# A change to a kernel

A Trainium2 kernel in Tile. Each change is traced through the code before it is run; then its result is given, and at the end why.

## The inputs

From the reference program:

~~~python
kernel_name = 'mk_flamingo_gated_d1_seqx_r4_b375f2'
~~~

The reference program's inputs, by name, type and shape:

~~~text
x: float32 [4, 512, 512]
ctx_1024: float32 [4, 512, 256]
g_xattn: float32 [1]
g_ffn: float32 [1]
L0_xattn_in_proj_w: float32 [512, 256]
L0_xattn_conv_w: float32 [512, 4]
L0_xattn_conv_b: float32 [512]
L0_xattn_x_proj_w: float32 [48, 512]
L0_xattn_dt_proj_w: float32 [512, 16]
L0_xattn_dt_proj_b: float32 [512]
L0_xattn_A_log: float32 [512, 16]
L0_xattn_D: float32 [512]
L0_ffn_W1: float32 [7, 512, 512]
L0_ffn_Wg: float32 [7, 512, 512]
L0_ffn_W2: float32 [7, 512, 512]
L0_ffn_Ws1: float32 [512, 512]
L0_ffn_Wsg: float32 [512, 512]
L0_ffn_Ws2: float32 [512, 512]
L0_ffn_gate_w: float32 [512, 7]
L0_ffn_gate_b: float32 [7]
L0_ffn_biases: float32 [7]
~~~

## The kernel

This version passes the check below. Lines that stand in the diff are not repeated here, as marked.

~~~python
from contextlib import ExitStack
import concourse.bass as bass
import concourse.tile as tile
from concourse import mybir
from concourse.bass import ts
from concourse.masks import make_identity
from concourse._compat import with_exitstack
F32 = mybir.dt.float32
AF = mybir.ActivationFunctionType
ALU = mybir.AluOpType
AX = mybir.AxisListType
PSUM = bass.MemoryType.PSUM
DRAM = bass.MemoryType.DRAM
P = 128
NS = 16
DR = 16
DCONV = 4
NE = 7
TOPK = 3
EPS = 1e-5
NG = 2
I32 = mybir.dt.int32
CW, CB, DTB, DD, AL = 0, 4, 5, 6, 7
NPAR = 7 + NS
@with_exitstack
def gated_ssm_moe(
    ctx: ExitStack,
    tc: tile.TileContext,
    x: bass.AP,
    ctxT: bass.AP,
    g: bass.AP,
    in_wT: bass.AP,
    par: bass.AP,
    x_wT: bass.AP,
    dt_wT: bass.AP,
    w1: bass.AP,
    wg: bass.AP,
    w2: bass.AP,
    ws1: bass.AP,
    wsg: bass.AP,
    ws2: bass.AP,
    gate_w: bass.AP,
    gate_bb: bass.AP,
    out: bass.AP,
):
    nc = tc.nc
    B, L, D = x.shape
    NC = D // P
    NK = ctxT.shape[1] // P
    NX = DR + 2 * NS
    NFULL = L * TOPK // P + 1
    NSLOT = (L * TOPK + NE * (P - 1)) // P
    const = ctx.enter_context(tc.tile_pool(name="const", bufs=1))
    one = ctx.enter_context(tc.tile_pool(name="one", bufs=1))
    two = ctx.enter_context(tc.tile_pool(name="two", bufs=2))
    store = ctx.enter_context(tc.tile_pool(name="store", bufs=1, space=DRAM))
    wpool = ctx.enter_context(tc.tile_pool(name="weights", bufs=2))
    small = ctx.enter_context(tc.tile_pool(name="small", bufs=2))
    dram = ctx.enter_context(tc.tile_pool(name="dram", bufs=2, space=DRAM))
    ps_h = ctx.enter_context(tc.tile_pool(name="ps_h", bufs=1, space=PSUM))
    ps_o = ctx.enter_context(tc.tile_pool(name="ps_o", bufs=1, space=PSUM))
# ... lines 62 to 69 stand in the diff
    nc.sync.dma_start(x_w, x_wT.rearrange("(c p) k -> p c k", p=P))
    dt_w = const.tile([DR, D], F32, tag="dt_w", name="dt_w")
# ... lines 72 to 83 stand in the diff
        nc.gpsimd.memset(tie[:, e, 0:e], 1.0)
    before = const.tile([P, P], F32, tag="before", name="before")
    nc.gpsimd.memset(before, 1.0)
    nc.gpsimd.affine_select(
        before, before, pattern=[[1, P]], compare_op=ALU.is_gt, fill=0.0, base=0, channel_multiplier=-1
    )
    every = const.tile([P, P], F32, tag="every", name="every")
    nc.gpsimd.memset(every, 1.0)
    full_at = const.tile([P, NC], F32, tag="full_at", name="full_at")
    nc.gpsimd.iota(full_at, pattern=[[P, NC]], base=0, channel_multiplier=0,
                   allow_small_or_imprecise_dtypes=True)
    slot_no = const.tile([P, NSLOT], F32, tag="slot_no", name="slot_no")
    nc.gpsimd.iota(slot_no, pattern=[[1, NSLOT]], base=0, channel_multiplier=0,
                   allow_small_or_imprecise_dtypes=True)
# ... lines 98 to 271 stand in the diff
        bj = bp.unsqueeze(2).to_broadcast(full)
        be = bp.unsqueeze(3).to_broadcast(full)
        nc.vector.tensor_tensor(gt, bj, be, ALU.is_gt)
        nc.vector.tensor_tensor(eq, bj, be, ALU.is_equal)
        nc.vector.tensor_tensor(eq, eq, tie.unsqueeze(1).to_broadcast(full), ALU.mult)
# ... lines 277 to 296 stand in the diff
        nc.vector.tensor_tensor(
            filled,
            off[:, NC, :].unsqueeze(2).to_broadcast([P, NE, NC]),
            full_at.unsqueeze(1).to_broadcast([P, NE, NC]),
            ALU.is_gt,
        )
        tiles = tile_("tiles", [NE])
        nc.vector.tensor_reduce(tiles, filled, AX.X, ALU.add)
        upto = tile_("upto", [NE])
        nc.vector.tensor_tensor_scan(upto, every[:, 0:NE], tiles, 0.0, ALU.mult, ALU.add)
        nc.vector.tensor_tensor(tiles, upto, tiles, ALU.subtract)
        pos = tile_("pos", [NC, NE])
        nc.vector.tensor_tensor(pos, pc[:, 0], off[:, 0:NC, :], ALU.add)
# ... lines 310 to 333 stand in the diff
            slot_no.unsqueeze(2).to_broadcast([P, NSLOT, NE]),
            upto.unsqueeze(1).to_broadcast([P, NSLOT, NE]),
            ALU.is_ge,
        )
        expert = tile_("expert", [NSLOT])
        nc.vector.tensor_reduce(expert, past, AX.X, ALU.add)
# ... lines 340 to 473 stand in the diff
    import concourse.tile as _tile
    from concourse import mybir as _mybir
    from concourse.bass_utils import run_bass_kernel_spmd as _run
    a = {k: _np.asarray(v) for k, v in inputs.items()}
    pre = "L0_xattn_"
    nch = a[pre + "D"].shape[0]
    col = lambda v: v.reshape(nch, -1)
    par = _np.concatenate(
        [col(a[pre + k]) for k in ("conv_w", "conv_b", "dt_proj_b", "D", "A_log")], axis=1
    )
    par = par.reshape(nch // P, P, NPAR).transpose(1, 0, 2)
    f = "L0_ffn_"
    ins = [
        ("x", a["x"]),
        ("ctxT", a["ctx_1024"].transpose(0, 2, 1)),
        ("g", _np.stack([a["g_xattn"], a["g_ffn"]], axis=1)),
        ("in_wT", a[pre + "in_proj_w"].T),
        ("par", par),
        ("x_wT", a[pre + "x_proj_w"].T),
        ("dt_wT", a[pre + "dt_proj_w"].T),
        ("w1", a[f + "W1"]), ("wg", a[f + "Wg"]), ("w2", a[f + "W2"]),
        ("ws1", a[f + "Ws1"]), ("wsg", a[f + "Wsg"]), ("ws2", a[f + "Ws2"]),
        ("gate_w", a[f + "gate_w"]),
        ("gate_bb", _np.concatenate([a[f + "gate_b"], a[f + "biases"]])[None, :]),
    ]
    nc = _bacc.Bacc("TRN2", target_bir_lowering=False, num_devices=1)
    arrays, args = {}, []
    for name, v in ins:
        v = _np.ascontiguousarray(v)
        arrays[f"in_{name}_dram"] = v
        args.append(
            nc.dram_tensor(f"in_{name}_dram", v.shape, _mybir.dt.from_np(v.dtype), kind="ExternalInput").ap()
        )
    args.append(nc.dram_tensor("out_0_dram", a["x"].shape, _mybir.dt.float32, kind="ExternalOutput").ap())
    with _tile.TileContext(nc) as tc:
        gated_ssm_moe(tc, *args)
    r = _run(nc, [arrays], core_ids=[0])
    return r.results[0]["out_0_dram"]
~~~

## The check

Each version is built for the chip and then run in the instruction-level simulator with its race detector on. The run must end, and the outputs must be finite and agree with the reference within bounds. A version can fail by a data race, a semaphore race, a deadlock, NaN or inf, wrong values, a read of memory that it has not written, or a refusal by the build. The simulator fills memory that was never written with NaN and refuses most reads of bytes that still belong to an earlier tile. Tile gives a tile its slot at its first write; tiles of one tag take their slots in the order in which the code first writes them, while other ready work may be reordered; a deadlock over slots is found when the kernel is built.

## Change 1, to the kernel above

~~~diff
--- before.py
+++ after.py
@@ -62,8 +62,18 @@
     ps_t = ctx.enter_context(tc.tile_pool(name="ps_t", bufs=2, space=PSUM))
     ps_s = ctx.enter_context(tc.tile_pool(name="ps_s", bufs=1, space=PSUM))
     ps_a = ctx.enter_context(tc.tile_pool(name="ps_a", bufs=2, space=PSUM))
+    ctx.enter_context(tc.manual_schedule())
     in_w = const.tile([P, NK, D], F32, tag="in_w", name="in_w")
     nc.sync.dma_start(in_w, in_wT.rearrange("(k p) e -> p k e", p=P))
+    def load_ctx(b):
+        cT = one.tile([P, NK, L], F32, tag="cT", name=f"cT_{b}")
+        nc.sync.dma_start(cT, ctxT[b].rearrange("(k p) l -> p k l", p=P))
+        return cT
+    def load_x(b):
+        xx = two.tile([P, NC, D], F32, tag="xx", name=f"xx_{b}")
+        nc.sync.dma_start(xx, x[b].rearrange("(c p) d -> p c d", p=P))
+        return xx
+    ctxs, xxs = {0: load_ctx(0)}, {}
     pr = const.tile([P, NC, NPAR], F32, tag="pr", name="pr")
     nc.sync.dma_start(pr, par)
     x_w = const.tile([P, NC, NX], F32, tag="x_w", name="x_w")
@@ -72,12 +82,18 @@
     nc.sync.dma_start(dt_w, dt_wT)
     gs = const.tile([P, 2], F32, tag="gs", name="gs")
     nc.sync.dma_start(gs, g.to_broadcast([P, 2]))
+    xxs[0] = load_x(0)
     gw = const.tile([P, NC, NE], F32, tag="gw", name="gw")
-    gbb = const.tile([P, 2, NE], F32, tag="gbb", name="gbb")
+    nc.sync.dma_start(gw, gate_w.rearrange("(c p) e -> p c e", p=P))
+    gb = const.tile([NE, 1], F32, tag="gb", name="gb")
+    nc.sync.dma_start(gb, gate_bb[:, 0:NE].rearrange("o e -> e o"))
+    bias = const.tile([P, NE], F32, tag="bias", name="bias")
+    nc.sync.dma_start(bias, gate_bb[:, NE : 2 * NE].to_broadcast([P, NE]))
+    between = const.tile([P, 1], F32, tag="between", name="between")
+    mhalf = const.tile([P, NC], F32, tag="mhalf", name="mhalf")
+    nc.gpsimd.memset(mhalf, -0.5)
     ident = const.tile([P, P], F32, tag="ident", name="ident")
     make_identity(nc, ident)
-    mhalf = const.tile([P, NC], F32, tag="mhalf", name="mhalf")
-    nc.gpsimd.memset(mhalf, -0.5)
     tie = const.tile([P, NE, NE], F32, tag="tie", name="tie")
     nc.gpsimd.memset(tie, 0.0)
     for e in range(1, NE):
@@ -98,174 +114,192 @@
     choice = const.tile([P, TOPK], F32, tag="choice", name="choice")
     nc.gpsimd.iota(choice, pattern=[[1, TOPK]], base=0, channel_multiplier=0,
                    allow_small_or_imprecise_dtypes=True)
-    xs = store.tile([NSLOT * P, D], F32, tag="xs", name="xs")
+    xs = [store.tile([NSLOT * P, D], F32, tag=f"xs{k}", name=f"xs{k}") for k in range(2)]
     ys = store.tile([NSLOT * P, D], F32, tag="ys", name="ys")
     empty = two.tile([P, D], F32, tag="xn", bufs=NC, name="empty")
     nc.gpsimd.memset(empty, 0.0)
-    nc.scalar.dma_start(
-        xs.rearrange("(i p) d -> p i d", p=P), empty.unsqueeze(1).to_broadcast([P, NSLOT, D])
-    )
-    nc.scalar.dma_start(
-        ys[NFULL * P :, :].rearrange("(i p) d -> p i d", p=P),
-        empty.unsqueeze(1).to_broadcast([P, NSLOT - NFULL, D]),
-    )
+    def clear():
+        for dst, n in ((xs[0], 0), (ys, NFULL), (xs[1], 0)):
+            nc.sync.dma_start(
+                dst[n * P :, :].rearrange("(i p) d -> p i d", p=P),
+                empty.unsqueeze(1).to_broadcast([P, NSLOT - n, D]),
+            )
     tg = const.tile([P, 2], F32, tag="tg", name="tg")
     nc.scalar.activation(tg, gs, AF.Tanh)
     a_neg = const.tile([P, NC, NS], F32, tag="a_neg", name="a_neg")
     nc.scalar.activation(a_neg, pr[:, :, AL : AL + NS], AF.Exp)
-    nc.vector.tensor_scalar(a_neg, a_neg, -1.0, None, ALU.mult)
-    def norm_stats(xx, what):
-        st = small.tile([P, NC, 6], F32, tag="st", name=f"st_{what}")
-        mv = small.tile([P, NC, 2], F32, tag=f"mv{what[0]}", name=f"mv_{what}")
-        for c in range(NC):
-            nc.vector.bn_stats(st[:, c, :], xx[:, c, :])
-            nc.vector.bn_aggr(mv[:, c, :], st[:, c, :])
+    def stats(st, mv, xx, c):
+        nc.vector.bn_stats(st[:, c, :], xx[:, c, :])
+        nc.vector.bn_aggr(mv[:, c, :], st[:, c, :])
+    def row_scale(mv, what):
         ve = small.tile([P, NC], F32, tag="ve", name=f"ve_{what}")
         nc.vector.tensor_scalar(ve, mv[:, :, 1], EPS, None, ALU.add)
         rstd = small.tile([P, NC], F32, tag=f"rstd{what[0]}", name=f"rstd_{what}")
         nc.gpsimd.tensor_tensor(rstd, ve, mhalf, ALU.pow)
-        return mv, rstd
-    def load(b):
-        cT = one.tile([P, NK, L], F32, tag="cT", name=f"cT_{b}")
-        nc.sync.dma_start(cT, ctxT[b].rearrange("(k p) l -> p k l", p=P))
-        xx = two.tile([P, NC, D], F32, tag="xx", name=f"xx_{b}")
-        nc.sync.dma_start(xx, x[b].rearrange("(c p) d -> p c d", p=P))
-        return cT, xx
-    def ssm(b, cT, xx, done):
-        mv, rstd = norm_stats(xx, f"z_{b}")
-        nmr = small.tile([P, NC], F32, tag="nmr", name=f"nmr_{b}")
+        nmr = small.tile([P, NC], F32, tag=f"nmr{what[0]}", name=f"nmr_{what}")
         nc.vector.scalar_tensor_tensor(nmr, mv[:, :, 0], -1.0, rstd, ALU.mult, ALU.mult)
+        return rstd, nmr
+    state = {}
+    def pre(b):
+        cT = ctxs.pop(b)
         u = one.tile([P, NC, L], F32, tag="u", name=f"u_{b}")
+        xcs = []
+        def silu(c):
+            nc.scalar.activation(u[:, c, :], xcs[c], AF.Silu)
         for c in range(NC):
-            pin = ps_s.tile([P, L], F32, tag="s", name=f"pin_{b}_{c}")
+            pin = spare(f"pin_{b}_{c}")
             for k in range(NK):
                 nc.tensor.matmul(pin, in_w[:, k, ts(c, P)], cT[:, k, :], start=(k == 0), stop=(k == NK - 1))
-            xp = two.tile([P, L + DCONV - 1], F32, tag="xp", name=f"xp_{b}_{c}")
-            nc.gpsimd.memset(xp[:, 0 : DCONV - 1], 0.0)
-            nc.scalar.copy(xp[:, DCONV - 1 :], pin)
             xc = two.tile([P, L], F32, tag="t", bufs=3, name=f"xc_{b}_{c}")
+            xcs.append(xc)
             last = CW + DCONV - 1
-            nc.vector.tensor_scalar(
-                xc, xp[:, DCONV - 1 :], pr[:, c, last : last + 1], pr[:, c, CB : CB + 1], ALU.mult, ALU.add
+            nc.scalar.activation(
+                xc, pin, AF.Identity, bias=pr[:, c, CB : CB + 1], scale=pr[:, c, last : last + 1]
             )
-            for k in range(DCONV - 1):
+            for k in range(1, DCONV):
                 nc.vector.scalar_tensor_tensor(
-                    xc, xp[:, k : k + L], pr[:, c, CW + k : CW + k + 1], xc, ALU.mult, ALU.add
+                    xc[:, k:], pin[:, 0 : L - k], pr[:, c, last - k : last - k + 1], xc[:, k:],
+                    ALU.mult, ALU.add,
                 )
-            nc.scalar.activation(u[:, c, :], xc, AF.Silu)
-            yield
-        pxd = ps_s.tile([P, L], F32, tag="s", name=f"pxd_{b}")
+            if c > 0:
+                silu(c - 1)
+            yield 2.3
+        silu(NC - 1)
+        pxd = spare(f"pxd_{b}")
         for c in range(NC):
             nc.tensor.matmul(pxd[:NX, :], x_w[:, c, :], u[:, c, :], start=(c == 0), stop=(c == NC - 1))
         xd = one.tile([NX, L], F32, tag="xd", name=f"xd_{b}")
         nc.scalar.copy(xd, pxd[:NX, :])
         rows = dram.tile([2, NS, L], F32, tag="rows", name=f"rows_{b}")
         nc.sync.dma_start(rows.rearrange("k n l -> (k n) l"), xd[DR:NX, :])
+        bcs = {0: load_bc(b, rows, 0), NG: load_bc(b, rows, NG)}
+        yield 2.0
         delta = one.tile([P, NC, L], F32, tag="delta", name=f"delta_{b}")
         y = one.tile([P, NC, L], F32, tag="y", name=f"y_{b}")
         z = [two.tile([P, NG, L], F32, tag="h", name=f"z_{b}_{i}") for i in range(NC // NG)]
         for c in range(NC):
-            pdt = ps_s.tile([P, L], F32, tag="s", name=f"pdt_{b}_{c}")
+            pdt = spare(f"pdt_{b}_{c}")
             nc.tensor.matmul(pdt, dt_w[:, ts(c, P)], xd[0:DR, :], start=True, stop=True)
-            nc.vector.tensor_scalar(delta[:, c, :], pdt, pr[:, c, DTB : DTB + 1], None, ALU.add)
-            zc = z[c // NG][:, c % NG, :]
-            nc.vector.scalar_tensor_tensor(zc, delta[:, c, :], -1.0, delta[:, c, :], ALU.mult, ALU.min)
-            nc.scalar.activation(zc, zc, AF.Exp)
-        yield
+            dtb = pr[:, c, DTB : DTB + 1]
+            nc.scalar.activation(z[c // NG][:, c % NG, :], pdt, AF.Abs, bias=dtb)
+            nc.scalar.activation(delta[:, c, :], pdt, AF.Relu, bias=dtb)
+            yield 1.0
+        for i in range(NC // NG):
+            nc.scalar.activation(z[i], z[i], AF.Exp, scale=-1.0)
+        yield 1.5
         for i in range(NC // NG):
             nc.scalar.activation(y[:, i * NG : (i + 1) * NG, :], z[i], AF.Ln, bias=1.0)
+        yield 1.0
         for c in range(NC):
             zc = z[c // NG][:, c % NG, :]
             wm = two.tile([P, L], F32, tag="t", bufs=3, name=f"wm_{b}_{c}")
-            nc.vector.tensor_scalar(wm, zc, 1.0, -1.0, ALU.add, ALU.add)
-            nc.vector.tensor_tensor(wm, zc, wm, ALU.subtract)
-            nc.vector.tensor_tensor(wm, wm, y[:, c, :], ALU.add)
-            nc.vector.scalar_tensor_tensor(delta[:, c, :], delta[:, c, :], 0.0, wm, ALU.max, ALU.add)
-            nc.vector.tensor_scalar(y[:, c, :], u[:, c, :], pr[:, c, DD : DD + 1], None, ALU.mult)
+            nc.vector.tensor_scalar(wm, zc, 1.0, None, ALU.add)
+            nc.vector.scalar_tensor_tensor(wm, wm, 1.0, zc, ALU.subtract, ALU.subtract)
+            nc.vector.tensor_tensor(wm, y[:, c, :], wm, ALU.subtract)
+            nc.vector.tensor_tensor(delta[:, c, :], delta[:, c, :], wm, ALU.add)
+            nc.scalar.activation(y[:, c, :], u[:, c, :], AF.Copy, scale=pr[:, c, DD : DD + 1])
             nc.vector.tensor_tensor(u[:, c, :], u[:, c, :], delta[:, c, :], ALU.mult)
-            yield
-        before_it = None
-        def in_turn(inst):
-            nonlocal before_it
-            if before_it is not None:
-                tc.add_manual_dep(
-                    inst.ins, before_it.ins.name,
-                    mybir.DependencyInfo(mybir.DependencyClass.NoSync, mybir.DependencyReason.DATA),
-                )
-            before_it = inst
+            yield 3.0
+        state[b] = u, delta, y, rows, bcs
+    def load_bc(b, rows, g0):
+        bc = two.tile([P, 2, NG, L], F32, tag="bc", name=f"bc_{b}_{g0}")
+        nc.sync.dma_start(bc, rows[:, g0 : g0 + NG, :].partition_broadcast(P))
+        return bc
+    def loop(b):
+        u, delta, y, rows, bcs = state[b]
+        szs, gates = [], []
         for g0 in range(0, NS, NG):
-            bc = two.tile([P, 2, NG, L], F32, tag="bc", name=f"bc_{b}_{g0}")
-            nc.sync.dma_start(bc, rows[:, g0 : g0 + NG, :].partition_broadcast(P))
+            bc = bcs.pop(g0)
             for c in range(NC):
                 who = f"{b}_{g0}_{c}"
                 h = two.tile([P, NG, L], F32, tag="h", name=f"h_{who}")
                 nc.gpsimd.tensor_tensor(
                     h, bc[:, 0], u[:, c, :].unsqueeze(1).to_broadcast([P, NG, L]), ALU.mult
                 )
+                if g0 + NG == NS and c > 0:
+                    gates.append((y[:, c - 1, :], szs[c - 1]))
+                    nc.gpsimd.tensor_tensor(y[:, c - 1, :], y[:, c - 1, :], szs[c - 1], ALU.mult)
                 for j in range(NG):
                     da = ps_a.tile([P, L], F32, tag="da", name=f"da_{who}_{j}")
                     nc.scalar.activation(
                         da, delta[:, c, :], AF.Exp, scale=a_neg[:, c, g0 + j : g0 + j + 1]
                     )
-                    in_turn(nc.vector.tensor_tensor_scan(h[:, j, :], da, h[:, j, :], 0.0, ALU.mult, ALU.add))
-                in_turn(nc.vector.tensor_tensor(h, h, bc[:, 1], ALU.mult))
+                    nc.vector.tensor_tensor_scan(h[:, j, :], da, h[:, j, :], 0.0, ALU.mult, ALU.add)
+                nc.vector.tensor_tensor(h, h, bc[:, 1], ALU.mult)
                 for j in range(NG):
-                    in_turn(nc.vector.tensor_tensor(y[:, c, :], y[:, c, :], h[:, j, :], ALU.add))
-                yield
-        for c in range(NC):
-            sz = two.tile([P, L], F32, tag="t", bufs=3, name=f"sz_{b}_{c}")
-            nc.scalar.activation(
-                sz, xx[:, c, :], AF.Silu, bias=nmr[:, c : c + 1], scale=rstd[:, c : c + 1]
-            )
-            nc.gpsimd.tensor_tensor(y[:, c, :], y[:, c, :], sz, ALU.mult)
-        yield
+                    nc.vector.tensor_tensor(y[:, c, :], y[:, c, :], h[:, j, :], ALU.add)
+                yield 5.0
+                if g0 == 8 and c == 0 and b + 1 < B:
+                    ctxs[b + 1] = load_ctx(b + 1)
+                if g0 == 10:
+                    if c == 0:
+                        st = small.tile([P, NC, 6], F32, tag="st", name=f"st_z_{b}")
+                        mv = small.tile([P, NC, 2], F32, tag="mvz", name=f"mv_z_{b}")
+                    stats(st, mv, xxs[b], c)
+                    if c == NC - 1:
+                        rstd, nmr = row_scale(mv, f"z_{b}")
+                if g0 == 12 and c == NC - 1:
+                    for k in range(NC):
+                        sz = two.tile([P, L], F32, tag="xn", bufs=NC, name=f"sz_{b}_{k}")
+                        szs.append(sz)
+                        nc.scalar.activation(
+                            sz, xxs[b][:, k, :], AF.Silu, bias=nmr[:, k : k + 1], scale=rstd[:, k : k + 1]
+                        )
+            if g0 + 2 * NG < NS:
+                bcs[g0 + 2 * NG] = load_bc(b, rows, g0 + 2 * NG)
+        nc.gpsimd.tensor_tensor(y[:, NC - 1, :], y[:, NC - 1, :], szs[NC - 1], ALU.mult)
+        state[b] = y
+    def post(b):
+        y, xx = state.pop(b), xxs[b]
+        st = small.tile([P, NC, 6], F32, tag="st", name=f"st_f_{b}")
+        mv = small.tile([P, NC, 2], F32, tag="mvf", name=f"mv_f_{b}")
         for t in range(NC):
-            pt = ps_s.tile([P, D], F32, tag="s", name=f"pt_{b}_{t}")
+            pt = spare(f"pt_{b}_{t}")
             for c in range(NC):
                 nc.tensor.transpose(pt[:, ts(c, P)], y[:, c, ts(t, P)], ident)
             nc.vector.scalar_tensor_tensor(xx[:, t, :], pt, tg[:, 0:1], xx[:, t, :], ALU.mult, ALU.add)
-        yield
-        mv2, rstd2 = norm_stats(xx, f"f_{b}")
+            stats(st, mv, xx, t)
+            yield 2.0
+        rstd, nmr = row_scale(mv, f"f_{b}")
         xnT = one.tile([P, NC, L], F32, tag="xnT", name=f"xnT_{b}")
         xns = []
         for t in range(NC):
             xn = two.tile([P, D], F32, tag="xn", bufs=NC, name=f"xn_{b}_{t}")
             xns.append(xn)
-            nc.vector.tensor_scalar(
-                xn, xx[:, t, :], mv2[:, t, 0:1], rstd2[:, t : t + 1], ALU.subtract, ALU.mult
+            nc.scalar.activation(
+                xn, xx[:, t, :], AF.Identity, bias=nmr[:, t : t + 1], scale=rstd[:, t : t + 1]
             )
-            pn = ps_s.tile([P, NC, P], F32, tag="s", name=f"pn_{b}_{t}")
+            pn = spare(f"pn_{b}_{t}").rearrange("p (c q) -> p c q", c=NC)
             for c in range(NC):
                 nc.tensor.transpose(pn[:, c, :], xn[:, ts(c, P)], ident)
             nc.scalar.copy(xnT[:, :, ts(t, P)], pn)
-            yield
-        done.append((xx, xnT, xns))
-    STEPS = 3 * NC + 1 + NC * NS // NG + 2
-    def route(b, xnT):
-        pg = ps_s.tile([P, NC, NE], F32, tag="s", name=f"pg_{b}")
+            yield 2.0
+        pl = spare(f"pl_{b}")
+        for c in range(NC):
+            nc.tensor.matmul(pl[:NE, :], gw[:, c, :], xnT[:, c, :], start=(c == 0), stop=(c == NC - 1))
+        lg = two.tile([P, L], F32, tag="t", bufs=3, name=f"lg_{b}")
+        nc.scalar.activation(lg[:NE, :], pl[:NE, :], AF.Identity, bias=gb)
+        yield 4.0
+        pg = spare(f"pg_{b}")[:, 0 : NC * NE].rearrange("p (t e) -> p t e", t=NC)
         for t in range(NC):
-            for c in range(NC):
-                nc.tensor.matmul(
-                    pg[:, t, :], xnT[:, c, ts(t, P)], gw[:, c, :], start=(c == 0), stop=(c == NC - 1)
-                )
+            nc.tensor.transpose(pg[:, t, :], lg[:NE, ts(t, P)], ident[:NE, :NE])
         def tile_(name, shape):
             return small.tile([P, *shape], F32, tag=name, name=f"{name}_{b}")
         def over_t(ap):
             return ap.unsqueeze(1).to_broadcast([P, NC, NE])
         def over_e(ap):
             return ap.unsqueeze(2).to_broadcast([P, NC, NE])
+        s = tile_("s", [NC])
+        nc.vector.tensor_reduce(s, pg, AX.X, ALU.max)
         pb = tile_("pb", [NC, NE])
-        nc.vector.tensor_tensor(pb, pg, over_t(gbb[:, 0, :]), ALU.add)
-        s = tile_("s", [NC])
-        nc.vector.tensor_reduce(s, pb, AX.X, ALU.max)
-        nc.vector.tensor_tensor(pb, pb, over_e(s), ALU.subtract)
+        nc.vector.tensor_tensor(pb, pg, over_e(s), ALU.subtract)
         nc.scalar.activation(pb, pb, AF.Exp)
         s2 = tile_("s2", [NC])
         nc.vector.tensor_reduce(s2, pb, AX.X, ALU.add)
         nc.vector.reciprocal(s2, s2)
         nc.vector.tensor_tensor(pb, pb, over_e(s2), ALU.mult)
         bp = tile_("bp", [NC, NE])
-        nc.vector.tensor_tensor(bp, pb, over_t(gbb[:, 1, :]), ALU.add)
+        nc.vector.tensor_tensor(bp, pb, over_t(bias), ALU.add)
         gt = tile_("gt", [NC, NE, NE])
         eq = tile_("eq", [NC, NE, NE])
         full = [P, NC, NE, NE]
@@ -277,20 +311,34 @@
         nc.vector.tensor_tensor(gt, gt, eq, ALU.add)
         rank = tile_("rank", [NC, NE])
         nc.vector.tensor_reduce(rank, gt, AX.X, ALU.add)
+        sel = tile_("sel", [NC, NE])
+        nc.vector.tensor_scalar(sel, rank, TOPK - 0.5, None, ALU.is_lt)
+        pc = spare(f"pc_{b}")[:, 0 : 2 * NC * NE].rearrange("p (k t e) -> p k t e", k=2, t=NC)
+        nc.tensor.matmul(pc[:, 0], before, sel, start=True, stop=True)
+        nc.tensor.matmul(pc[:, 1], every, sel, start=True, stop=True)
         we = tile_("we", [NC, NE])
-        nc.vector.scalar_tensor_tensor(we, rank, TOPK - 0.5, pb, ALU.is_lt, ALU.mult)
+        nc.vector.tensor_tensor(we, sel, pb, ALU.mult)
         s3 = tile_("s3", [NC])
         nc.vector.tensor_reduce(s3, we, AX.X, ALU.add)
         nc.vector.reciprocal(s3, s3)
         nc.vector.tensor_scalar(s3, s3, tg[:, 1:2], None, ALU.mult)
         nc.vector.tensor_tensor(we, we, over_e(s3), ALU.mult)
-        sel = tile_("sel", [NC, NE])
-        nc.vector.tensor_scalar(sel, rank, TOPK - 0.5, None, ALU.is_lt)
-        pc = ps_s.tile([P, 2, NC, NE], F32, tag="s", name=f"pc_{b}")
-        nc.tensor.matmul(pc[:, 0], before, sel, start=True, stop=True)
-        nc.tensor.matmul(pc[:, 1], every, sel, start=True, stop=True)
+        chosen = [P, NC, TOPK, NE]
+        eqk = tile_("eqk", [NC, TOPK, NE])
+        for t in range(NC):
+            nc.vector.tensor_tensor(
+                eqk[:, t],
+                rank[:, t, :].unsqueeze(1).to_broadcast([P, TOPK, NE]),
+                choice.unsqueeze(2).to_broadcast([P, TOPK, NE]),
+                ALU.is_equal,
+            )
+        pk = tile_("pk", [NC, TOPK, NE])
+        nc.vector.tensor_tensor(pk, eqk, we.unsqueeze(2).to_broadcast(chosen), ALU.mult)
+        wk = tile_("wk", [NC, TOPK])
+        nc.vector.tensor_reduce(wk, pk, AX.X, ALU.add)
         off = tile_("off", [NC + 1, NE])
         nc.vector.memset(off[:, 0, :], 0.0)
+        yield 7.0
         for t in range(NC):
             nc.vector.tensor_tensor(off[:, t + 1, :], off[:, t, :], pc[:, 1, t, :], ALU.add)
         filled = tile_("filled", [NE, NC])
@@ -310,24 +358,20 @@
         nc.vector.scalar_tensor_tensor(
             pos, tiles.unsqueeze(1).to_broadcast([P, NC, NE]), float(P), pos, ALU.mult, ALU.add
         )
-        chosen = [P, NC, TOPK, NE]
-        eqk = tile_("eqk", [NC, TOPK, NE])
-        for t in range(NC):
-            nc.vector.tensor_tensor(
-                eqk[:, t],
-                rank[:, t, :].unsqueeze(1).to_broadcast([P, TOPK, NE]),
-                choice.unsqueeze(2).to_broadcast([P, TOPK, NE]),
-                ALU.is_equal,
-            )
         pk = tile_("pk", [NC, TOPK, NE])
         nc.vector.tensor_tensor(pk, eqk, pos.unsqueeze(2).to_broadcast(chosen), ALU.mult)
         posk = tile_("posk", [NC, TOPK])
         nc.vector.tensor_reduce(posk, pk, AX.X, ALU.add)
         place = small.tile([P, NC, TOPK], I32, tag="place", name=f"place_{b}")
         nc.vector.tensor_copy(place, posk)
-        nc.vector.tensor_tensor(pk, eqk, we.unsqueeze(2).to_broadcast(chosen), ALU.mult)
-        wk = tile_("wk", [NC, TOPK])
-        nc.vector.tensor_reduce(wk, pk, AX.X, ALU.add)
+        for t in range(NC):
+            for k in range(TOPK):
+                put = nc.gpsimd.indirect_dma_start(
+                    xs[b % 2], bass.IndirectOffsetOnAxis(ap=place[:, t, k : k + 1], axis=0), xns[t], None
+                )
+                tc.declare_no_dep(put.ins, group=f"put_{b}", reason="places are all different")
+                tc.add_to_no_dep_group(f"put_{b}", put.ins)
+                nc.gpsimd.memset(between, 0.0)
         past = tile_("past", [NSLOT, NE])
         nc.vector.tensor_tensor(
             past,
@@ -340,134 +384,265 @@
         table = small.tile([P, NSLOT + 1], I32, tag="table", name=f"table_{b}")
         nc.vector.tensor_scalar(table[:, 0:NSLOT], expert, NE - 1.0, None, ALU.min)
         nc.vector.tensor_copy(table[:, NSLOT : NSLOT + 1], upto[:, NE - 1 : NE])
-        return place, wk, table
-    def gather_tokens(b, xns, place):
-        for t in range(NC):
-            for k in range(TOPK):
-                nc.gpsimd.indirect_dma_start(
-                    xs, bass.IndirectOffsetOnAxis(ap=place[:, t, k : k + 1], axis=0), xns[t], None
-                )
-    def load_expert(what, s1, sg, s2):
-        got = []
-        for tag, src in (("w1", s1), ("wg", sg), ("w2", s2)):
-            t = wpool.tile([P, NC, D], F32, tag=tag, name=f"{tag}_{what}")
-            nc.sync.dma_start(t, src)
-            got.append(t)
-        return got
-    def shared(b, xnT, xx, tick):
-        t1, tgw, t2 = load_expert(f"s{b}", *(w.rearrange("(c p) h -> p c h", p=P) for w in (ws1, wsg, ws2)))
-        hT = one.tile([P, NC, L], F32, tag="hTs", name=f"hTs_{b}")
-        for hc in range(NC):
-            p1 = ps_h.tile([P, L], F32, tag="p1", name=f"p1s_{b}_{hc}")
-            for c in range(NC):
-                nc.tensor.matmul(p1, t1[:, c, ts(hc, P)], xnT[:, c, :], start=(c == 0), stop=(c == NC - 1))
-            p2 = ps_h.tile([P, L], F32, tag="p2", name=f"p2s_{b}_{hc}")
-            for c in range(NC):
-                nc.tensor.matmul(p2, tgw[:, c, ts(hc, P)], xnT[:, c, :], start=(c == 0), stop=(c == NC - 1))
-            sg = two.tile([P, L], F32, tag="sg", name=f"sgs_{b}_{hc}")
-            nc.scalar.activation(sg, p1, AF.Silu)
-            nc.vector.tensor_tensor(hT[:, hc, :], sg, p2, ALU.mult)
-            tick()
-        for t in range(NC):
-            po = ps_o.tile([P, D], F32, tag="po", name=f"pos_{b}_{t}")
-            for hc in range(NC):
-                nc.tensor.matmul(po, hT[:, hc, ts(t, P)], t2[:, hc, :], start=(hc == 0), stop=(hc == NC - 1))
-            nc.vector.scalar_tensor_tensor(xx[:, t, :], po, tg[:, 1:2], xx[:, t, :], ALU.mult, ALU.add)
-    def turned(src, what):
-        pt = ps_t.tile([P, NC, P], F32, tag="pt", name=f"pt_{what}")
-        for c in range(NC):
-            nc.tensor.transpose(pt[:, c, :], src[:, ts(c, P)], ident)
-        t = two.tile([P, NC, P], F32, tag="turned", bufs=4, name=f"turned_{what}")
-        nc.scalar.copy(t, pt)
-        return t
-    def tile_in(b, i, table):
-        what = f"{b}_{i}"
+        yield 4.0
+        ready[b] = xnT, place, wk, table
+    ready = {}
+    front = True
+    n_spare = 0
+    def spare(name):
+        nonlocal n_spare
+        n_spare += 1
+        if front:
+            pool, tag = ((ps_s, "s"), (ps_h, "p1"), (ps_t, "pt"), (ps_h, "p2"), (ps_t, "pt"), (ps_o, "po"))[n_spare % 6]
+            return pool.tile([P, L], F32, tag=tag, name=name)
+        return ps_s.tile([P, L], F32, tag="s", name=name)
+    class Weights:
+        def __init__(self, what, src):
+            self.what, self.src, self.t = what, src, {}
+        def load(self, k, into=None):
+            t = into or wpool.tile([P, NC, D], F32, tag=f"w{k}", name=f"w{k}_{self.what}")
+            nc.sync.dma_start(t, self.src(k))
+            self.t[k] = t
+    def shared_weights(b):
+        return Weights(f"s{b}", lambda k: (ws1, wsg, ws2)[k].rearrange("(c p) h -> p c h", p=P))
+    def tile_weights(b, i, table):
         e = nc.values_load(
             table[0:1, i : i + 1], engines=[mybir.EngineType.SP], min_val=0, max_val=NE - 1,
             skip_runtime_bounds_check_because="a count of comparisons, cut off at NE - 1",
         )
-        xt = two.tile([P, D], F32, tag="xt", name=f"xt_{what}")
-        nc.sync.dma_start(xt, xs[ts(i, P), :])
-        t1, tgw, t2 = load_expert(
-            what, *(w[bass.ds(e, 1)].rearrange("o (c p) h -> p (o c) h", p=P) for w in (w1, wg, w2))
+        return Weights(
+            f"{b}_{i}", lambda k: (w1, wg, w2)[k][bass.ds(e, 1)].rearrange("o (c p) h -> p (o c) h", p=P)
         )
-        xT = turned(xt, f"x_{what}")
-        p1 = ps_h.tile([P, D], F32, tag="p1", name=f"p1_{what}")
+    def turn(src, what):
+        pt = ps_t.tile([P, NC, P], F32, tag="pt", name=f"pt_{what}")
         for c in range(NC):
-            nc.tensor.matmul(p1, xT[:, c, :], t1[:, c, :], start=(c == 0), stop=(c == NC - 1))
-        p2 = ps_h.tile([P, D], F32, tag="p2", name=f"p2_{what}")
+            nc.tensor.transpose(pt[:, c, :], src[:, ts(c, P)], ident)
+        return pt
+    def turned(pt, what):
+        t = two.tile([P, NC, P], F32, tag="turned", bufs=3, name=f"turned_{what}")
+        nc.scalar.copy(t, pt)
+        return t
+    def mm(pool, tag, name, lhs, rhs):
+        p = pool.tile([P, D], F32, tag=tag, name=name)
         for c in range(NC):
-            nc.tensor.matmul(p2, xT[:, c, :], tgw[:, c, :], start=(c == 0), stop=(c == NC - 1))
-        h = two.tile([P, D], F32, tag="sg", name=f"sg_{what}")
-        nc.scalar.activation(h, p1, AF.Silu)
-        nc.vector.tensor_tensor(h, h, p2, ALU.mult)
-        return b, i, h, t2
-    def tile_out(b, i, h, t2):
-        what = f"{b}_{i}"
-        hT = turned(h, f"h_{what}")
-        po = ps_o.tile([P, D], F32, tag="po", name=f"po_{what}")
-        for c in range(NC):
-            nc.tensor.matmul(po, hT[:, c, :], t2[:, c, :], start=(c == 0), stop=(c == NC - 1))
-        yo = two.tile([P, D], F32, tag="yo", name=f"yo_{what}")
-        nc.scalar.copy(yo, po)
-        nc.sync.dma_start(ys[ts(i, P), :], yo)
-    def rest(b, i, table, n):
+            nc.tensor.matmul(p, lhs(c), rhs(c), start=(c == 0), stop=(c == NC - 1))
+        return p
+    def rows_in(b, i):
+        xt = two.tile([P, D], F32, tag="xt", name=f"xt_{b}_{i}")
+        nc.sync.dma_start(xt, xs[b % 2][ts(i, P), :])
+        return xt
+    def rest(b, i, table, n, into):
         with tc.If(n > i):
-            tile_out(*tile_in(b, i, table))
+            what = f"{b}_{i}"
+            w = tile_weights(b, i, table)
+            for k in range(3):
+                w.load(k, into[k])
+            xT = turned(turn(rows_in(b, i), f"x_{what}"), f"x_{what}")
+            p1 = mm(ps_h, "p1", f"p1_{what}", lambda c: xT[:, c, :], lambda c: w.t[0][:, c, :])
+            p2 = mm(ps_h, "p2", f"p2_{what}", lambda c: xT[:, c, :], lambda c: w.t[1][:, c, :])
+            h = two.tile([P, D], F32, tag="sg", name=f"h_{what}")
+            nc.scalar.activation(h, p1, AF.Silu)
+            nc.vector.tensor_tensor(h, h, p2, ALU.mult)
+            hT = turned(turn(h, f"h_{what}"), f"h_{what}")
+            po = mm(ps_o, "po", f"po_{what}", lambda c: hT[:, c, :], lambda c: w.t[2][:, c, :])
+            yo = two.tile([P, D], F32, tag="yo", name=f"yo_{what}")
+            nc.scalar.copy(yo, po)
+            nc.sync.dma_start(ys[ts(i, P), :], yo)
             if i + 1 < NSLOT:
-                rest(b, i + 1, table, n)
+                rest(b, i + 1, table, n, into)
     def combine(b, xx, place, wk):
+        def add(t, k, got):
+            nc.vector.scalar_tensor_tensor(
+                xx[:, t, :], got, wk[:, t, k : k + 1], xx[:, t, :], ALU.mult, ALU.add
+            )
+            if k == TOPK - 1:
+                nc.sync.dma_start(out[b, ts(t, P), :], xx[:, t, :])
+        behind = []
         for t in range(NC):
             for k in range(TOPK):
                 got = two.tile([P, D], F32, tag="got", bufs=3, name=f"got_{b}_{t}_{k}")
                 nc.gpsimd.indirect_dma_start(
                     got, None, ys, bass.IndirectOffsetOnAxis(ap=place[:, t, k : k + 1], axis=0)
                 )
-                nc.vector.scalar_tensor_tensor(
-                    xx[:, t, :], got, wk[:, t, k : k + 1], xx[:, t, :], ALU.mult, ALU.add
-                )
-            nc.sync.dma_start(out[b, ts(t, P), :], xx[:, t, :])
-    TICKS = NC + NFULL - 1
-    cT, xx = load(0)
-    nc.sync.dma_start(gw, gate_w.rearrange("(c p) e -> p c e", p=P))
-    nc.sync.dma_start(gbb.rearrange("p k e -> p (k e)"), gate_bb.to_broadcast([P, 2 * NE]))
-    done = []
-    for _ in ssm(0, cT, xx, done):
-        pass
-    left = None
-    for b in range(B):
-        xx, xnT, xns = done.pop()
-        place, wk, table = route(b, xnT)
-        gather_tokens(b, xns, place)
-        if left is not None:
-            combine(*left)
-        following, ticks, taken = iter(()), 0, 0
-        if b + 1 < B:
-            following = ssm(b + 1, *load(b + 1), done)
-        def tick():
-            nonlocal ticks, taken
-            ticks += 1
-            while taken * TICKS < ticks * STEPS:
-                taken += 1
-                next(following, None)
-        shared(b, xnT, xx, tick)
-        pending = None
-        for i in range(NFULL):
-            got = tile_in(b, i, table)
-            if pending is not None:
-                tile_out(*pending)
-            pending = got
-            tick()
-        tile_out(*pending)
-        for _ in following:
-            pass
+                behind.append((t, k, got))
+                if len(behind) == 3:
+                    add(*behind.pop(0))
+                    yield
+        for a in behind:
+            add(*a)
+        if b + 2 < B:
+            xxs[b + 2] = load_x(b + 2)
+        yield
+    SLOT = 3.5
+    def experts(b, left):
+        xnT, place, wk, table = ready.pop(b)
+        xx = xxs[b]
+        ws = held.pop(b)
         n = nc.values_load(
             table[0:1, NSLOT : NSLOT + 1], min_val=0, max_val=NSLOT,
             skip_runtime_bounds_check_because="no more tiles than NSLOT can be in use",
         )
-        rest(b, NFULL, table, n)
-        left = b, xx, place, wk
-    combine(*left)
+        W = {-1: ws, 0: tile_weights(b, 0, table)}
+        for k in range(3):
+            W[0].load(k)
+        hTs = one.tile([P, NC, L], F32, tag="hTs", name=f"hTs_{b}")
+        xt, xT, hs, hT = {}, {}, {}, {}
+        prev = left if left is not None else iter(())
+        def others():
+            return 0.75 if next(prev, 0) is None else 0.0
+        def sgs(hc, p1):
+            sg = two.tile([P, L], F32, tag="sg", name=f"sgs_{b}_{hc}")
+            nc.scalar.activation(sg, p1, AF.Silu)
+            return sg
+        p2, sg = None, None
+        for hc in range(NC):
+            p1 = mm(ps_h, "p1", f"p1s_{b}_{hc}", lambda c: ws.t[0][:, c, ts(hc, P)], lambda c: xnT[:, c, :])
+            if p2 is not None:
+                nc.vector.tensor_tensor(hTs[:, hc - 1, :], sg, p2, ALU.mult)
+            yield SLOT, 0.7 + others()
+            sg = sgs(hc, p1)
+            p2 = mm(ps_h, "p2", f"p2s_{b}_{hc}", lambda c: ws.t[1][:, c, ts(hc, P)], lambda c: xnT[:, c, :])
+            yield SLOT, others()
+        W[1] = tile_weights(b, 1, table)
+        W[1].load(0)
+        W[1].load(1)
+        xt[0], xt[1] = rows_in(b, 0), rows_in(b, 1)
+        nc.vector.tensor_tensor(hTs[:, NC - 1, :], sg, p2, ALU.mult)
+        def second(t):
+            pos = mm(ps_o, "po", f"pos_{b}_{t}", lambda c: hTs[:, c, ts(t, P)], lambda c: ws.t[2][:, c, :])
+            if t == NC - 1:
+                W[1].load(2)
+            return pos
+        def sum_up(t, pos):
+            nc.vector.scalar_tensor_tensor(xx[:, t, :], pos, tg[:, 1:2], xx[:, t, :], ALU.mult, ALU.add)
+        pos = {}
+        pt = turn(xt[0], f"x_{b}_0")
+        ptx, pth, po = {}, {}, {}
+        xT[0] = turned(pt, f"x_{b}_0")
+        last_tile = NFULL - 1
+        for i in range(NFULL + 1):
+            real = i <= last_tile
+            if real:
+                what = f"{b}_{i}"
+                p1 = mm(ps_h, "p1", f"p1_{what}", lambda c: xT[i][:, c, :], lambda c: W[i].t[0][:, c, :])
+            if i - 2 in po:
+                yo = two.tile([P, D], F32, tag="yo", name=f"yo_{b}_{i - 2}")
+                nc.scalar.copy(yo, po.pop(i - 2))
+                nc.sync.dma_start(ys[ts(i - 2, P), :], yo)
+            if real and 2 <= i + 1 <= last_tile:
+                W[i + 1].load(2)
+            if i in (0, 1):
+                yield SLOT, others()
+                if i == 1:
+                    sum_up(1, pos[1])
+                pos[2 * i] = second(2 * i)
+            if real:
+                yield SLOT, others()
+            if real:
+                h = two.tile([P, D], F32, tag="sg", name=f"h_{what}")
+                nc.scalar.activation(h, p1, AF.Silu)
+                hs[i] = h
+                if i + 2 <= last_tile:
+                    W[i + 2] = tile_weights(b, i + 2, table)
+                    W[i + 2].load(0)
+            if i - 1 in hs:
+                pth[i - 1] = turn(hs.pop(i - 1), f"h_{b}_{i - 1}")
+            if i in (0, 1):
+                sum_up(2 * i, pos[2 * i])
+            if real:
+                p2 = mm(ps_h, "p2", f"p2_{what}", lambda c: xT[i][:, c, :], lambda c: W[i].t[1][:, c, :])
+                yield SLOT + 0.6, 0.2 + others()
+            if i - 1 in pth:
+                hT[i - 1] = turned(pth.pop(i - 1), f"h_{b}_{i - 1}")
+            if real:
+                nc.vector.tensor_tensor(hs[i], hs[i], p2, ALU.mult)
+                if i + 2 <= last_tile:
+                    W[i + 2].load(1)
+            if i + 1 <= last_tile:
+                pt = turn(xt.pop(i + 1), f"x_{b}_{i + 1}")
+                xT[i + 1] = turned(pt, f"x_{b}_{i + 1}")
+                if i + 2 <= last_tile:
+                    xt[i + 2] = rows_in(b, i + 2)
+            if i == 0:
+                pos[1] = second(1)
+            if i == 1:
+                pos[3] = second(3)
+                yield SLOT, others()
+                sum_up(3, pos[3])
+            if i - 1 in hT:
+                po[i - 1] = mm(
+                    ps_o, "po", f"po_{b}_{i - 1}", lambda c: hT[i - 1][:, c, :], lambda c: W[i - 1].t[2][:, c, :]
+                )
+            yield SLOT + 0.6, 0.7 + others()
+            if i == last_tile:
+                into = [
+                    wpool.tile([P, NC, D], F32, tag=f"w{k}", name=f"w{k}_r{b}") for k in range(3)
+                ]
+            if i == last_tile and b + 1 < B:
+                held[b + 1] = shared_weights(b + 1)
+                for k in range(2):
+                    held[b + 1].load(k)
+        i = last_tile
+        yo = two.tile([P, D], F32, tag="yo", name=f"yo_{b}_{i}")
+        nc.scalar.copy(yo, po.pop(i))
+        nc.sync.dma_start(ys[ts(i, P), :], yo)
+        if b + 1 < B:
+            held[b + 1].load(2)
+        for _ in prev:
+            pass
+        rest(b, NFULL, table, n, into)
+        lefts[b] = combine(b, xx, place, wk)
+    held, lefts = {}, {}
+    def ssm_line():
+        nonlocal clear
+        yield from pre(0)
+        clear()
+        held[0] = shared_weights(0)
+        for k in range(3):
+            held[0].load(k)
+        xxs[1] = load_x(1)
+        for b in range(B):
+            yield from loop(b)
+            a, z = post(b), pre(b + 1) if b + 1 < B else iter(())
+            while True:
+                d = next(a, None)
+                if d is None:
+                    break
+                yield d
+                d = next(z, None)
+                if d is not None:
+                    yield d
+            yield None
+            for d in z:
+                yield d
+    line = ssm_line()
+    tV = tP = 0.0
+    def advance_ssm():
+        nonlocal tV
+        d = next(line, 0)
+        if d:
+            tV += d
+        return d
+    while advance_ssm() is not None:
+        pass
+    left = None
+    for b in range(B):
+        front = False
+        tP = max(tP, tV)
+        for pe, dve in experts(b, left):
+            tP += pe
+            tV += dve
+            while tV < tP:
+                d = advance_ssm()
+                if d is None:
+                    break
+                if d == 0:
+                    break
+        while b + 1 < B and b + 1 not in ready:
+            advance_ssm()
+        left = lefts.pop(b)
+    for _ in left:
+        pass
 def kernel(**inputs):
     import numpy as _np
     import concourse.bacc as _bacc
~~~

### Trace

1. Hunks in order.
 - Setup: `tc.manual_schedule()`; `load_ctx`, `load_x`; `gbb` split into `gb` [7,1] and `bias` [128,7]; `between`; `mhalf` moved earlier.
 - Stores: `xs` becomes two DRAM tiles, zeroing moves into `clear()`; the `a_neg` block loses a line; `stats`, `row_scale`.
 - `pre`: convolution reads PSUM `pin`, softplus rewritten, tags `t`, `h`, `u`, `delta`, `y`. `loop`: scan, tags `bc`, `h`, `da`, `xn`. `post`: transposes, gate, ranking, scatter.
 - Experts: `Weights` (tags `w0`..`w2`, 2 slots), `rest`, `combine`, `experts`, and a driver that interleaves generators.

2. Setup. `gb` is DMA-written from `gate_bb[:, 0:NE]` before `lg` uses it as a bias on 7 partitions, and `bias` before `over_t(bias)`. `gw` and `mhalf` are written before their first reads. `between` is only a memset target. Each new name has a writer.

3. `xn` has four slots: `empty`, then four `sz`, then four `xn` per batch. Does `empty` hold a slot too long? `clear()` runs after `pre(0)`, before `loop(0)` writes any `sz`, so the fourth `sz` waits only for issued DMAs. The `xn` tiles follow the `sz` gates, and the next `sz` follow the scatters. Closed.

4. Convolution. `xc` starts as `pin * w[3] + b`; for k = 1..3 it adds `pin[:, 0:512-k] * w[3-k]` into `xc[:, k:]`. At k = 3, column 3 takes input 0 with tap 0. This is the causal sum the padded version made. VectorE has only one PSUM tensor input here, `pin`; `xc` is in SBUF.

5. Can the single-slot tag `s` block once `front` is False? `pc` spans `yield 7.0`. In `post` that is yield 10: four turns, four norms, `pl`, then this. `pre(b+1)` alternates: steps 1-4 `pin`, 5 `pxd`, 6-9 `pdt`, 10 Exp. Step 10 takes no PSUM, so the VectorE adds that read `pc` have no blocked instruction ahead. Every other spare tile is read out within its own step. Closed by that count. While `front` holds, six rotating tags leave more room.

6. PSUM total: `p1`, `p2`, `po`, two `pt`, `s`, two `da`: eight banks.

7. Weights, tag `w2`. The shared weights and tile 0 take the two slots. At i = 1, `W[i + 1].load(2)` comes before `second(3)`, which ends the shared use and issues `W[1].load(2)`. Does SP stall something PE needs before `second(3)`? `p1` and `p2` of tile 1 use loads issued earlier, and `xt[2]` was requested at i = 0. PE reaches `second(3)`, frees the slot, then `po_0` frees the other for `W[1]`. At i = 2, `W[3].load(2)` needs the release by `po_1`; `W[1].load(2)` and `xt[3]` lie ahead of it on SP. With the first released slot reused, it moves on. At i = 12 the pattern ends with no load past `last_tile`.

8. Other expert tags. `po` is written for pos0, pos1, pos2, pos3, po_0, each summed or copied before the next. `sg`: `h_2` needs `h_0`, turned at i = 1. `turned`, three slots: x0, x1, hT0, then x2 takes x0's slot after `p2_0`. At i = 12, `into` is created, but the `held[b + 1]` loads write first and take an earlier released slot; `rest` writes later. No cycle appears.

9. Scatter. Twelve DMAs per batch write `xs[b % 2]` in one no-dependency group. Can two collide? Each `place` is the expert's start plus the count before the token, so destinations differ, as the Trainium skill's DMA page requires of indices within one DMA. The `clear()` writes are outside the group.

10. Softplus. `z` = Abs(d), then Exp with scale -1, so e^-|d|; `y` = Ln(1 + z). `wm` = ((1 + z) - 1) - z is the rounding error of the sum, and `y - wm` corrects it. `delta` starts as Relu(d), then adds that. So `delta` = max(d, 0) + log(1 + e^-|d|), positive everywhere. The correction's sign is right.

11. Decay. The remaining line is `nc.scalar.activation(a_neg, pr[:, :, AL : AL + NS], AF.Exp)`. The removed one is `nc.vector.tensor_scalar(a_neg, a_neg, -1.0, None, ALU.mult)`. Is the sign put back elsewhere? The host packs raw `A_log` into `par`. `loop` computes `AF.Exp, scale=a_neg[...]` on `delta[:, c, :]`, with no minus. Step 10 leaves `delta` positive. No printed line negates either factor.

12. Consequence. The ScalarE page gives func(scale * in + bias), so `da` = exp(+delta * exp(A_log)), above 1 at every column. The scan does h = da * h + input over 512 columns. For state 0, with delta near 0.7 and a rate of 1, column 1 carries a factor 2, column 10 about 1e3, and column 127 about 4e38, past the fp32 limit of 3.4e38. With rate 16, one step is about 7e4 and overflow comes near column 8. Infinities of either sign are multiplied by C and added into `y`, and opposite ones give NaN. `y` reaches the residual through transposes. With tiny deltas, growth could stay finite but would still be wrong.

13. Ranking. Steps 2 to 9 find no certain earlier stop; the slot order in step 7 is the riskiest of them, closed by release after `po_1`. The lost negation acts on every schedule, in the first batch's scan. The forecast is overflow to inf and then NaN, with finite wrong values as the lesser possibility.

Verdict before the run: it produces NaN or inf (chance of passing: 3 in 100).

### Result

The version produced NaN or inf.

~~~text
NonfiniteError: h_0_2_3_339 has 86 nonfinite elements, 0.06561279296875%
~~~

## Trying a fix

Steps 11 and 12 found this fault. The tile `h_0_2_3` is batch 0, `g0` = 2, `c` = 3 in `loop`; its 86 nonfinite elements are 0.0656 percent of 128 x 2 x 512. A repair must supply the minus sign once, for instance on `a_neg`, before any scan.

~~~diff
--- before.py
+++ after.py
@@ -129,4 +129,5 @@
     a_neg = const.tile([P, NC, NS], F32, tag="a_neg", name="a_neg")
     nc.scalar.activation(a_neg, pr[:, :, AL : AL + NS], AF.Exp)
+    nc.vector.tensor_scalar(a_neg, a_neg, -1.0, None, ALU.mult)
     def stats(st, mv, xx, c):
         nc.vector.bn_stats(st[:, c, :], xx[:, c, :])
~~~

With `a_neg` negative and `delta` not negative, every `da` is at most 1, so the scan cannot grow by its decay. The added instruction takes no new tile and runs before `pre(0)`, waiting only for the Exp, which needs the `pr` load issued earlier. The build already accepted the slot order. What remains is a fault that the nonfinite stop could have hidden, for instance one later than the first scan, in routing, scatter or experts. Chance of passing: 90 in 100.

The patched version passed the check.

The run confirms that the one restored line is enough for this check; the patched version was not run on a chip. The patch cures the fault. It takes back only the removal of that line from the change. No printed line shows the slip elsewhere. The change's other hunks passed together, so none is proven alone.

## Why change 1 failed

The rule comes from the code: the discretised decay is exp(delta * A) with A = -exp(`A_log`), so exactly one factor of the exponent has to be negative. Before the change, `nc.vector.tensor_scalar(a_neg, a_neg, -1.0, None, ALU.mult)` saw to that. A chip would be harmed too (not run): the ScalarE page gives func(scale * in + bias), so the same growth follows there, and tiles that stay finite are wrong as well.

The trace in hindsight. The forecast was right, and for the real cause. Step 11 decided it, with step 10 supplying the positive `delta` and step 12 the growth over the scan. One side count is false. Step 5 says "six rotating tags"; the tuple has six entries but five tags, `s`, `p1`, `pt`, `p2` and `po`, since `pt` stands twice.

Step 12's delta near 0.7 and rates of 1 and 16 were guesses, because neither the `A_log` values nor those of `delta` are printed. The closures of steps 2 to 9 fit the patched version, which keeps those lines and passed. No second fault showed.

To carry over. When a rewrite drops a line that negates a value in place, follow that value's sign to each of its uses and check that another line restores it. A name such as `a_neg` is no evidence of the sign it holds.
